# A change to a kernel

A Trainium2 kernel in raw Bass. Each change is traced through the code before it is run; then its result is given, and at the end why.

## The inputs

From the reference program:

~~~python
kernel_name = 'mk_adaln_d2_jaxref_r8_d86b5f'
~~~

The reference program's inputs, by name, type and shape:

~~~text
L0_attn_x: float32 [8, 512, 128]
L0_attn_w_qkv: float32 [384, 128]
L0_attn_w_out: float32 [128, 128]
L0_ffn_gate_kernel: float32 [128, 8]
L0_ffn_w0_kernel: float32 [8, 128, 256]
L0_ffn_w1_kernel: float32 [8, 128, 256]
L0_ffn_wo_kernel: float32 [8, 256, 128]
L0_c: float32 [8, 128]
L0_wmod: float32 [128, 768]
L1_attn_ln_g: float32 [128]
L1_attn_ln_b: float32 [128]
L1_attn_W_hidden: float32 [128, 512]
L1_attn_b_hidden: float32 [512]
L1_attn_W_qk: float32 [128, 256]
L1_attn_b_qk: float32 [256]
L1_attn_os_gamma: float32 [2, 256]
L1_attn_os_beta: float32 [2, 256]
L1_attn_W_out: float32 [256, 128]
L1_attn_b_out: float32 [128]
L1_ffn_w1: float32 [8, 128, 512]
L1_ffn_b1: float32 [8, 512]
L1_ffn_w2: float32 [8, 512, 128]
L1_ffn_b2: float32 [8, 128]
L1_c: float32 [8, 128]
L1_wmod: float32 [128, 768]
~~~

## The kernel

This version passes the check below. Parts that the changes do not touch are left out, as marked.

~~~python
import numpy as np
import concourse.bass as bass
from concourse import mybir
from contextlib import ExitStack
NB, S, D = 8, 512, 128
P = 128
NT = S // P
HEADS, HD = 16, 8
# ... lines 9 to 15 stand in the diff
QK = 256
HCH = 4
FCH = 4
EPS = 1e-5
HID_ORDER = (0, 2, 1, 3)
# ... lines 21 to 27 stand in the diff
    ("A", "mT"): [(g,) for g in range(1, GROUPS)],
    ("A", "mrow"): [(g,) for g in range(1, GROUPS)],
    ("A", "pvs"): [(g,) for g in range(GROUPS - 1)],
    ("A", "pvT"): [(g,) for g in range(GROUPS - 1)],
    ("A", "onorm"): [(g,) for g in range(GROUPS - 1)],
# ... lines 33 to 37 left out
    ("P", "rot"): [(n,) for n in range(4)],
    ("P", "split"): [(n,) for n in range(2)],
# ... lines 40 to 46 stand in the diff
    ("C", "qkz"): [(p,) for p in range(2)],
    ("C", "qks"): [(p,) for p in range(2)],
# ... lines 49 to 57 left out
SLOTS = {
# ... lines 59 to 67 left out
    ("P", "v"): dict(pe=(34.4,), act=(36.7,)),
    ("P", "split"): dict(pool=(31.1, 29.3), act=(30.9, 6.7)),
# ... lines 70 to 81 stand in the diff
    ("A", "mT"): dict(pe=(15.25, 15.86)),
    ("A", "mrow"): dict(sp=(94.95, 48.17), act=(15.1, 15.6)),
    ("A", "pvs"): dict(act=(15.8, 17.11)),
    ("A", "pvT"): dict(pe=(17.15, 17.09)),
    ("A", "onorm"): dict(dve=(17.15, 17.21)),
    ("A", "load"): dict(sp=(-104.1,)),
    ("A", "vcopy"): dict(pool=(-114.6,)),
    ("A", "wog"): dict(dve=(263.15,)),
# ... lines 90 to 151 left out
def order_of(engine):
    at = []
    for (stage, step), slots in SLOTS.items():
# ... lines 155 to 172 left out
}
PER_BATCH = {
# ... lines 175 to 184 stand in the diff
    "b_tanh": UNITS, "b_u": UNITS, "b_mu": UNITS, "b_down": 2 * NEX, "b_sc": 2 * NEX, "b_acc": NEX - 1, "b_t": 1,
    "b_x2": 1,
# ... lines 187 to 196 left out
def adaln_two_layers(nc, a, out):
# ... lines 198 to 201 left out
    AX = mybir.AxisListType.X
    ctx = ExitStack()
# ... lines 204 to 226 stand in the diff
        iota8 = sb("iota8", [P, NEX])
        wp_hi, wp_lo = sb("wp_hi", [P, 5, P], f32r), sb("wp_lo", [P, 5, P], f32r)
# ... lines 229 to 244 left out
        hp_hi, hp_lo = sb("hp_hi", [P, S], f32r), sb("hp_lo", [P, S], f32r)
        pmod = sb("pmod", [P, 2])
# ... lines 247 to 255 stand in the diff
        mpart = sb("mpart", [P, PARTS, 16], bf16)
        mrow = sb("mrow", [PARTS * 16, P], bf16)
        pvs, rsum, otok, x1 = sb("pvs", [P, S]), sb("rsum", [P, 16]), sb("otok", [P, NT, D]), sb("x1", [P, NT, D])
# ... lines 259 to 261 left out
        hb_hi, hb_lo = sb("hb_hi", [P, S], f32r), sb("hb_lo", [P, S], f32r)
# ... lines 263 to 280 left out
        vg = sb("vg", [P, 2, S])
# ... lines 282 to 284 left out
        uz, u2 = sb("uz", [P, S]), sb("u2", [P, S])
        hth, hz = u2, uz
        ea = u2[:, :].rearrange("p (n c) -> p n c", n=2)
        stats = {n: sb(f"stats_{n}", [P, NT, 6]) for n in "pbcd"}
        mv = {n: sb(f"mv_{n}", [P, NT, 2]) for n in "pbcd"}
# ... lines 290 to 296 stand in the diff
        s_c = ctx.enter_context(nc.semaphore("constants_loaded"))
        s_c2 = ctx.enter_context(nc.semaphore("late_constants_loaded"))
        s_sx = ctx.enter_context(nc.semaphore("setup_pe"))
        s_sv = ctx.enter_context(nc.semaphore("setup_vector"))
        s_sa = ctx.enter_context(nc.semaphore("setup_scalar"))
# ... lines 302 to 309 stand in the diff
        tanc = [acc[:, 2, 0:NB], acc[:, 3, 0:NB]]
        silc = [acc[:, 0, 64:64 + NB], acc[:, 1, 64:64 + NB]]
        wmod = [kq[:, 0, :, :].rearrange("p t n -> p (t n)")[:, 0:6 * D],
                kq[:, 1, :, :].rearrange("p t n -> p (t n)")[:, 0:6 * D]]
        mu_f = mu[:, :, :].rearrange("p a s -> p (a s)")
        modr = [mu_f[0:NB, L * 2 * S:L * 2 * S + 6 * D] for L in range(2)]
        modt = [scaled[0:NB, 0:2, :].rearrange("p t d -> p (t d)"), th[0:NB, 0:2 * D]]
        wqT, w2T = x2, hc
        x_d = a["L0_attn_x"].rearrange("b (t p) d -> b p t d", p=P)
        out_d = out.rearrange("b (t p) d -> b p t d", p=P)
        block = ctx.enter_context(nc.Block())
        def walk(eng, name, do, hooks, ready):
# ... lines 322 to 356 stand in the diff
            if not live:
                for s in {u[0] for u in seq}:
# ... lines 359 to 368 stand in the diff
            for wait in bank_waits(uses, b, stage, step, *args):
                after(eng, *wait)
# ... lines 371 to 377 left out
        def _(sp):
            count = [0, 0]
            def const(dst, src, late=0, **kw):
                sp.dma_start(dst, src, **kw).then_inc((s_c, s_c2)[late], 16)
                count[late] += 1
            for L in range(2):
                with nc.allow_non_contiguous_dma("column forms of small vectors"):
# ... lines 385 to 393 stand in the diff
            const(sinT[:, :], a["sinT"])
            assert count[0] == N_CONST, count[0]
            def late_loads():
                def const2(dst, src, **kw):
                    const(dst, src, 1, **kw)
                row = lambda name: a[name].rearrange("(o n) -> o n", o=1)
                const2(raw0.rearrange("p (e h) -> p e h", e=NEX), a["L0_ffn_w0_kernel"].rearrange("e p h -> p e h"))
                const2(raw1.rearrange("p (e h) -> p e h", e=NEX), a["L0_ffn_w1_kernel"].rearrange("e p h -> p e h"))
                const2(raw_h, a["L1_attn_W_hidden"])
                const2(bh[:, :], a["L1_attn_b_hidden"].rearrange("(c p) -> p c", p=P), allow_slow_non_contiguous=True)
                for n in range(2):
                    const2(gam[:, n, :], a["L1_attn_os_gamma"][n:n + 1, :].to_broadcast([P, QK]))
                    const2(bet[:, n, :], a["L1_attn_os_beta"][n:n + 1, :].to_broadcast([P, QK]))
# ... lines 407 to 410 left out
                const2(bqk[:, :], row("L1_attn_b_qk").to_broadcast([P, QK]))
                const2(ln_gb[:, 0:1], a["L1_attn_ln_g"].rearrange("(p o) -> p o", o=1))
                const2(ln_gb[:, 1:2], a["L1_attn_ln_b"].rearrange("(p o) -> p o", o=1))
                const2(wout[:, :, :], a["L1_attn_W_out"].rearrange("(c p) d -> p c d", p=P))
# ... lines 415 to 422 stand in the diff
                sp.dma_start(mod_d[L], modr[L]).then_inc(s_md, 16)
                sp.wait_ge(s_md, 16 * (L + 1))
# ... lines 425 to 430 left out
            def mod_cols(L, b, n):
                return mod_d[L, b, n * D:(n + 2) * D].rearrange("(n d) -> d n", d=D)
            def mod_row(L, b, n):
                return mod_d[L, b, n * D:(n + 1) * D].rearrange("(o d) -> o d", o=1).to_broadcast([P, D])
# ... lines 435 to 471 stand in the diff
                    .then_inc(sig["b_in"], 16)
                after_all(sp, ("b_x2", b - 1, 1))
                sp.dma_start(x1[:, :, :], x_d[b]).then_inc(sig["a_xin"], 16)
                sp.dma_start(gb0[:, :], mod_row(0, b, 5)).then_inc(sig["b_in"], 16)
            def c_load(b):
                after_all(sp, ("c_res", b - 1, 2))
                sp.dma_start(crow[:, :, :].rearrange("p n d -> p (n d)"), mod_d[1, b, 0:3 * D]
                             .rearrange("(o d) -> o d", o=1).to_broadcast([P, 3 * D])).then_inc(sig["c_in"], 16)
            def c_loadu(b):
                after_all(sp, ("c_u2", b - 1, FCH))
# ... lines 482 to 501 left out
            sp.wait_ge(sig["c_stored"], 16 * NB)
        @block.tensor
        def _(pe):
            pe.wait_ge(s_c, 16 * N_CONST)
            for n in range(4):
                last = nc.tensor.transpose(m0[:, n * P:(n + 1) * P], raw_qkv[:, n, :], ident[:, :])
            last.then_inc(s_sx, 1)
# ... lines 509 to 516 stand in the diff
                pe.wait_ge(s_sv, SV_SPLIT)
            def ready():
                pe.wait_ge(s_c2, 16 * N_LATE)
# ... lines 520 to 526 stand in the diff
                    bank_free(pe, uses, b, *step, *g)
                    for t in range(NT):
                        last = nc.tensor.transpose(bank_ap[:, t * P:(t + 1) * P], src[:, t, :], ident[:, :])
# ... lines 530 to 532 left out
            b_xT = transposes(m0, xbn, "b_xT", ("b_xn", 1), M0_USES, "B", "xT")
            c_xT = transposes(m1, xcn, "c_xT", ("c_xn2", 1), M1_USES, "C", "xT")
            c_xT3 = transposes(m1, xdn, "c_xT3", ("c_xn3", 1), M1_USES, "C", "xT3")
            oT_t = transposes(m0, otok, "a_oT", ("a_o", GROUPS), M0_USES, "B", "oT")
# ... lines 537 to 541 left out
            def v(b):
                bank_free(pe, M1_USES, b, "P", "v")
                for t in range(NT):
                    at = slice(t * P, (t + 1) * P)
# ... lines 546 to 556 stand in the diff
                    after_all(pe, ("a_mp", b, 4 * (g + 1)), *bank_waits(M0_USES, b, stage, "mT", g))
                    nc.tensor.transpose(m0[0:PARTS * 16, 0:P // 2].bitcast(bf16),
                                        mpart[:, :, :].rearrange("p n c -> p (n c)"),
# ... lines 560 to 580 stand in the diff
                    n = g[0] if g else GROUPS - 1
                    after(pe, "a_pvs", b, n + 1)
                    bank_free(pe, M0_USES, b, stage, step, *g)
                    for t in range(NT):
                        last = nc.tensor.transpose(m0[:, t * P:(t + 1) * P], pvs4[:, t, :], ident[:, :])
                    last.then_inc(sig["a_pvT"], 1)
                return run
            def y(b):
# ... lines 589 to 591 left out
                for t in range(NT):
                    at = slice(t * P, (t + 1) * P)
# ... lines 594 to 602 left out
            def w0(b, u):
                if u == 0:
                    after(pe, "b_lo", b, 1)
                at = slice(u * P, (u + 1) * P)
                after(pe, "b_u", b, u)
                mm3(w0p[:, :], e0_hi[:, at], e0_lo[:, at], hb_hi[:, :], hb_lo[:, :]).then_inc(sig["b_w0"], 1)
            def w1_(b, u):
                at = slice(u * P, (u + 1) * P)
                after(pe, "b_mu", b, u)
                mm3(w1p[:, :], e1_hi[:, at], e1_lo[:, at], hb_hi[:, :], hb_lo[:, :]).then_inc(sig["b_w1"], 1)
            def down(b, e, h):
                after(pe, "b_mu", b, 2 * e + 2)
                bank_free(pe, M0_USES, b, "B", "down", e, h)
                for t in range(2 * h, 2 * h + 2):
                    at = slice(t * P, (t + 1) * P)
# ... lines 618 to 621 left out
            def qk(b, p):
                after(pe, "c_nT", b, 1)
                bank_free(pe, M1_USES, b, "C", "qk", p)
                for n in range(2):
                    at = slice((2 * p + n) * P, (2 * p + n + 1) * P)
                    last = nc.tensor.matmul(m1[:, n * QK:(n + 1) * QK], nt[:, at], wqk[:, :], start=True, stop=True)
                last.then_inc(sig["c_qk"], 1)
            def hid(b, c):
                after(pe, "c_lo", b, 1)
                bank_free(pe, M1_USES, b, "C", "hid", c)
                at = slice(c * P, (c + 1) * P)
                mm3(m1[:, :], wh_hi[:, at], wh_lo[:, at], n_hi[:, :], n_lo[:, :]).then_inc(sig["c_hp"], 1)
# ... lines 634 to 642 left out
            def c_out(b):
# ... lines 644 to 646 left out
                for t in range(NT):
                    at = slice(t * P, (t + 1) * P)
# ... lines 649 to 651 left out
            def up(b, c):
# ... lines 653 to 656 left out
                at = slice(c * P, (c + 1) * P)
                nc.tensor.matmul(m1[:, :], w1[:, at], nt3, start=True, stop=True).then_inc(sig["c_up"], 1)
            def dn(b, h):
# ... lines 660 to 662 left out
                for t in range(2 * h, 2 * h + 2):
                    at = slice(t * P, (t + 1) * P)
# ... lines 665 to 668 left out
            walk(pe, "pe", {("P", "xT"): p_xT, ("P", "proj"): proj, ("P", "v"): v, ("P", "max"): smax,
                      ("P", "mT"): mT("P"),
                      ("A", "max"): smax, ("A", "mT"): mT("A"), ("A", "exp"): sexp, ("A", "pv"): pvm,
                      ("A", "pvT"): pvT("A", "pvT"), ("B", "pvlast"): lambda b: pvm(b, GROUPS - 1, NT - 1),
# ... lines 673 to 678 left out
        def _(act):
            act.wait_ge(s_c, 16 * N_CONST)
# ... lines 681 to 687 stand in the diff
                nc.scalar.activation(wh_hi[:, :], raw_h, ACT.Copy).then_inc(s_sa, 1)
                nc.scalar.activation(bhh[:, :], bh[:, :], ACT.Copy, scale=0.5).then_inc(s_sa, 1)
# ... lines 690 to 695 left out
            def copy_in(name, src, dst, wait, free):
                def run(b):
                    after(act, wait, b, 1)
                    after(act, free, b - 1, 1)
                    nc.scalar.activation(dst, src, ACT.Copy).then_inc(sig[name], 1)
                return run
            def modulate(name, src, dst, mod, wait, ready, rounded=None):
                shift, scale = mod
                def run(b):
                    after(act, wait, b, 1)
                    after(act, *ready(b))
                    nc.scalar.activation(dst, src, ACT.Identity, bias=shift, scale=scale).then_inc(sig[name], 1)
# ... lines 708 to 713 left out
            def normalise(key, src, dst, wait, name, free):
                def run(b):
                    after(act, wait, b, 1)
                    after(act, *free(b))
                    for t in range(NT):
                        last = nc.scalar.activation(dst[:, t, :], src[:, t, :], ACT.Identity,
                                                    bias=shift_n[key][:, t:t + 1], scale=rstd[key][:, t:t + 1])
                    last.then_inc(sig[name], 1)
# ... lines 722 to 736 stand in the diff
                nc.scalar.activation(pvs[:, :], pv[:, :], ACT.Copy).then_inc(sig["a_pvs"], 1)
# ... lines 738 to 741 left out
                    .then_inc(sig["p_vn"], 1)
# ... lines 743 to 749 stand in the diff
            def part1(b, n):
                after(act, "p_rem", b, n + 1)
                nc.scalar.activation(parts[:, 1, :], rem[:, :], ACT.Copy).then_inc(sig["p_part1"], 1)
            def route(b):
                after(act, "b_dif", b, 1)
                nc.scalar.activation(pw[:, 1, :, :], pw[:, 0, :, :], ACT.Exp).then_inc(sig["b_e2"], 1)
            def w0(b, u):
                after(act, "b_w0", b, u + 1)
                after(act, "b_u", b, u)
                nc.scalar.activation(th[:, :], w0p[:, :], ACT.Tanh, scale=0.5).then_inc(sig["b_tanh"], 1)
# ... lines 760 to 828 left out
        def _(dve):
            V = nc.vector
            done = [0]
            def link(ins):
                ins.then_inc(s_sv, 1)
                done[0] += 1
                dve.wait_ge(s_sv, done[0])
# ... lines 836 to 839 left out
            dve.wait_ge(s_c, 16 * N_CONST)
            link(V.tensor_copy(identb[:, :], ident[:, :]))
            dve.wait_ge(s_sa, 2)
            for L in range(2):
                link(V.scalar_tensor_tensor(out=tanc[L], in0=tanc[L], scalar=1.0, in1=rawc[L], op0=ALU.add,
                                            op1=ALU.mult))
                link(V.tensor_scalar(silc[L], tanc[L], 0.5, None, ALU.mult))
            assert done[0] == SV_SILU
            def mod_rows(L):
# ... lines 849 to 855 stand in the diff
                    gt, sg = r[:, n * D:(n + 1) * D], t[:, 0:D]
                    mg = t[:, D:2 * D]
                    link(V.tensor_scalar(sg, gt, 0.0, 2.0, ALU.is_ge, ALU.mult))
                    link(V.tensor_scalar(sg, sg, -1.0, None, ALU.add))
                    link(V.tensor_scalar(mg, gt, -1.0, None, ALU.mult))
                    link(V.tensor_tensor(mg, mg, gt, ALU.max))
                    link(V.tensor_scalar(mg, mg, 0.25, None, ALU.max))
                    link(V.tensor_tensor(gt, mg, sg, ALU.mult))
                assert done[0] == SV_MOD[L], (L, done[0])
            def split_weights():
                dve.wait_ge(s_sx, SX_END)
                mod_rows(0)
# ... lines 868 to 877 stand in the diff
                assert done[0] == SV_SPLIT, done[0]
            def late():
                mod_rows(1)
                dve.wait_ge(s_sa, SA_END)
                link(V.tensor_tensor(wh_lo[:, :], raw_h, as_f32(wh_hi[:, :]), ALU.subtract))
                link(V.tensor_tensor(e0_lo[:, :], raw0, as_f32(e0_hi[:, :]), ALU.subtract))
# ... lines 884 to 888 left out
            def norm_stats(key, src, wait, name):
# ... lines 890 to 912 left out
            def mparts(b, g):
# ... lines 914 to 921 left out
                after(dve, "a_mp", b, 4 * g + 3)
# ... lines 923 to 937 stand in the diff
                return b_[:, :].rearrange("p (t d) -> p t d", t=NT)
            def do_x1(b):
                after(dve, "a_y", b, 1)
                after(dve, "a_xin", b, 16)
                V.tensor_tensor(x1[:, :, :], bank_t(m0), x1[:, :, :], ALU.add).then_inc(sig["a_x1"], 1)
            def do_wog(b):
                after(dve, "a_in", b, 16)
                after(dve, "a_y", b - 1, 1)
                V.tensor_tensor(wog[:, :], wo0T[:, :], ga[:, :], ALU.mult).then_inc(sig["a_wog"], 1)
# ... lines 947 to 985 left out
            def w0(b, u):
                after(dve, "b_tanh", b, u + 1)
                after(dve, "b_down", b, max(2 * (u // 2 - 1), 0))
                V.scalar_tensor_tensor(out=mu[:, u % 4, :], in0=th[:, :], scalar=1.0, in1=w0p[:, :],
                                       op0=ALU.add, op1=ALU.mult).then_inc(sig["b_u"], 1)
            def w1_(b, u):
                after(dve, "b_w1", b, u + 1)
                after(dve, "b_u", b, u + 1)
                V.tensor_tensor(mu[:, u % 4, :], mu[:, u % 4, :], w1p[:, :], ALU.mult).then_inc(sig["b_mu"], 1)
            def do_x2(b):
                after(dve, "b_acc", b, NEX - 1)
                after(dve, "b_in", b, 32)
                V.tensor_tensor(acc[:, :, :], acc[:, :, :], over_t(gb0[:, :]), ALU.mult).then_inc(sig["b_t"], 1)
# ... lines 999 to 1001 left out
            def mod(b):
# ... lines 1003 to 1005 left out
                V.tensor_tensor(hc[:, :, :], xcn[:, :, :], over_t(crow[:, 1, :]), ALU.mult).then_inc(sig["c_m1"], 1)
                after(dve, "c_m1", b, 1)
                V.tensor_tensor(hc[:, :, :], hc[:, :, :], over_t(crow[:, 0, :]), ALU.add).then_inc(sig["c_h"], 1)
            def kgb(b, p):
# ... lines 1010 to 1012 left out
                at = slice(2 * p, 2 * p + 2)
                V.tensor_tensor(kq[:, 1, at, :], qz[:, :, :], gam[:, 1, :].unsqueeze(1).to_broadcast([P, 2, QK]),
                                ALU.mult).then_inc(sig["c_gk"], 1)
# ... lines 1016 to 1018 left out
            def qkz(b, p):
# ... lines 1020 to 1024 left out
                V.tensor_tensor(qz[:, :, :], m1[:, :].rearrange("p (n c) -> p n c", n=2),
                                bqk[:, :].unsqueeze(1).to_broadcast([P, 2, QK]), ALU.add).then_inc(sig["c_qz"], 1)
            def qks(b, p):
                after(dve, "c_qt", b, p + 1)
                V.scalar_tensor_tensor(out=qz[:, :, :], in0=qt[:, :, :], scalar=1.0, in1=qz[:, :, :], op0=ALU.add,
                                       op1=ALU.mult).then_inc(sig["c_qs"], 1)
            def hids(b, c):
# ... lines 1032 to 1036 left out
                V.scalar_tensor_tensor(out=sil[n % 2], in0=hth[:, :], scalar=1.0, in1=hz[:, :], op0=ALU.add,
                                       op1=ALU.mult).then_inc(sig["c_hs"], 1)
                if n % 2:
                    after(dve, "c_hs", b, n + 1)
                    after(dve, "c_o", b - 1, 1)
                    V.tensor_tensor(vg[:, n // 2, :], sil[0], sil[1], ALU.mult).then_inc(sig["c_vg"], 1)
            def simmax(b):
# ... lines 1044 to 1047 left out
                V.tensor_scalar(cst[:, 1, :], cst[:, 0, :], 1.0 / S, None, ALU.mult).then_inc(sig["c_nms"], 1)
            def simsum(b):
                after(dve, "c_ea", b, 2)
                V.reciprocal(cst[:, 3, :], cst[:, 2, :]).then_inc(sig["c_r"], 1)
# ... lines 1052 to 1061 left out
            def res(b):
# ... lines 1063 to 1069 left out
                V.tensor_tensor(tc[:, :, :], tc[:, :, :], over_t(crow[:, 2, :]), ALU.mult).then_inc(sig["c_res"], 1)
# ... lines 1071 to 1073 left out
            def upa(b, c):
                after(dve, "c_u2", b, c + 1)
                V.scalar_tensor_tensor(out=u2[:, :], in0=u2[:, :], scalar=1.0, in1=uz[:, :], op0=ALU.add,
                                       op1=ALU.mult).then_inc(sig["c_ub"], 1)
            def upg(b, c):
                after(dve, "c_ut", b, c + 1)
                V.scalar_tensor_tensor(out=gl[:, c, :], in0=u2[:, :], scalar=1.0, in1=uz[:, :], op0=ALU.add,
                                       op1=ALU.mult).then_inc(sig["c_gl"], 1)
            def fin(b, h):
                after(dve, "c_dn", b, h + 1)
                t = slice(2 * h, 2 * h + 2)
                V.scalar_tensor_tensor(out=tc3[:, t, :], in0=bank_t(m1)[:, t, :], scalar=0.5,
                                       in1=b2[:, :].unsqueeze(1).to_broadcast([P, 2, D]),
                                       op0=ALU.mult, op1=ALU.add).then_inc(sig["c_y1"], 1)
# ... lines 1088 to 1108 left out
        def _(pool):
            G = nc.gpsimd
            pool.wait_ge(s_c, 16 * N_CONST)
            def ready():
                pool.wait_ge(s_sa, SA_END)
                G.tensor_tensor(e1_lo[:, :], raw1, as_f32(e1_hi[:, :]), ALU.subtract).then_inc(s_sg, 1)
# ... lines 1115 to 1118 left out
            def deviation(key, wait, eps, name, nm):
                def run(b):
                    after_all(pool, (wait, b, 1))
# ... lines 1122 to 1131 left out
            def lower(src, hi_, dst, wait, name):
                def run(b):
                    after(pool, wait, b, 1)
                    G.tensor_tensor(dst[:, :], src, as_f32(hi_[:, :]), ALU.subtract).then_inc(sig[name], 1)
# ... lines 1136 to 1140 left out
            def split2(b, n):
                after(pool, "p_part0", b, n + 1)
                G.tensor_tensor(rem[:, :], rem[:, :], parts[:, 0, :], ALU.subtract).then_inc(sig["p_rem"], 1)
            def split3(b, n):
                after(pool, "p_part1", b, n + 1)
                G.tensor_tensor(parts[:, 2, :], rem[:, :], parts[:, 1, :], ALU.subtract).then_inc(sig["p_part2"], 1)
# ... lines 1147 to 1152 left out
            def qgb(b, p):
# ... lines 1154 to 1156 left out
                at = slice(2 * p, 2 * p + 2)
                G.tensor_tensor(kq[:, 0, at, :], qz[:, :, :], gam[:, 0, :].unsqueeze(1).to_broadcast([P, 2, QK]),
                                ALU.mult).then_inc(sig["c_g"], 1)
# ... lines 1160 to 1179 left out
N_CONST, N_LATE = 12, 17
# ... lines 1181 to 1188 left out
PER_BATCH.update({n + "s": 1 for n in ("p_mv", "b_mv", "c_mv", "c_mv2", "c_mv3", "b_top")})
_INS = ['L0_attn_x', 'L0_attn_w_qkv', 'L0_attn_w_out', 'L0_ffn_gate_kernel', 'L0_ffn_w0_kernel', 'L0_ffn_w1_kernel',
# ... lines 1191 to 1193 left out
def shape_constants():
    ids = np.arange(HD // 2, dtype=np.float32)
# ... lines 1196 to 1202 stand in the diff
def kernel(**inputs):
    import concourse.bacc as bacc
    from concourse.bass_utils import run_bass_kernel_spmd
    nc = bacc.Bacc("TRN2", target_bir_lowering=False, num_devices=1)
    arrays, args = {}, {}
    given = {name: np.ascontiguousarray(inputs[name]) for name in _INS}
    for name, value in {**given, **shape_constants()}.items():
        arrays[f"in_{name}"] = value
        args[name] = nc.dram_tensor(f"in_{name}", value.shape, mybir.dt.from_np(value.dtype), kind="ExternalInput").ap()
# ... lines 1212 to 1215 left out
~~~

## The check

Each version is built for the chip and then run in the instruction-level simulator with its race detector on. The run must end, and the outputs must be finite and agree with the reference within bounds. A version can fail by a data race, a semaphore race, a deadlock, NaN or inf, wrong values, a read of memory that it has not written, or a refusal by the build. The simulator fills memory that was never written with NaN and refuses most reads of bytes that still belong to an earlier tile.

## Change 1, to the kernel above

~~~diff
--- before.py
+++ after.py
@@ -9,7 +9,11 @@
 GH = 4
 GROUPS = HEADS // GH
 PARTS = 3
-STACK = HD * PARTS * PARTS
+PAIRS = HEADS // 2
+GP = GH // 2
+PRODUCTS = ((0, 0), (1, 0), (2, 0), (0, 1), (1, 1), (0, 2))
+STACK = HD * len(PRODUCTS)
+HALF = 64
 NEX, HID = 8, 256
 HALVES = HID // P
 UNITS = NEX * HALVES
@@ -21,7 +25,7 @@
 GELU_C, GELU_A = 0.7978845608028654, 0.044715
 LAG = {"P": -1, "A": 0, "B": 1, "C": 2}
 INSTANCES = {
-    ("A", "exp"): [(g, kt, j) for g in range(GROUPS) for kt in range(NT) for j in range(GH)],
+    ("A", "exp"): [(g, kt, j) for g in range(GROUPS) for kt in range(NT) for j in range(GP)],
     ("A", "max"): [(g, n) for g in range(1, GROUPS) for n in range(16)],
     ("A", "pv"): [(g, kt) for g in range(GROUPS) for kt in range(NT)][:-1],
     ("A", "mparts"): [(g,) for g in range(1, GROUPS)],
@@ -40,7 +44,6 @@
     ("P", "split2"): [(n,) for n in range(2)],
     ("P", "split3"): [(n,) for n in range(2)],
     ("P", "store"): [(n,) for n in range(2)],
-    ("P", "stack"): [(g,) for g in range(GROUPS)],
     ("P", "max"): [(0, n) for n in range(16)],
     ("P", "mparts"): [(0,)], ("P", "mT"): [(0,)], ("P", "mrow"): [(0,)],
     ("C", "qk"): [(p,) for p in range(2)],
@@ -70,12 +73,12 @@
     ("P", "split2"): dict(pool=(39.05, 26.12), act=(31.9, 9.61)),
     ("P", "split3"): dict(pool=(58.8, 36.75)),
     ("P", "store"): dict(sp=(178.95, 1.26)),
-    ("P", "stack"): dict(sp=(183.6, 27.82)),
+    ("P", "stack"): dict(sp=(183.6,)),
     ("P", "max"): dict(pe=(46.4, 1.01), dve=(46.4, 0.96)),
     ("P", "mparts"): dict(dve=(67.35,)),
     ("P", "mT"): dict(pe=(216.5,)),
     ("P", "mrow"): dict(sp=(262.25,), act=(170.45,)),
-    ("A", "exp"): dict(pe=(-0.3, 1.03), act=(-0.2, 1.03)),
+    ("A", "exp"): dict(pe=(-0.3, 2.06), act=(-0.2, 2.06)),
     ("A", "max"): dict(pe=(-0.9, 1), dve=(-0.7, 0.99)),
     ("A", "pv"): dict(pe=(3.6, 4.15)),
     ("A", "mparts"): dict(dve=(15.1, 15.46)),
@@ -175,10 +178,10 @@
     "p_nm": 1, "b_nm": 1, "c_nm1": 1, "c_nm2": 1, "c_nm3": 1,
     "p_in": 16, "p_inm": 16, "p_mv": 1, "p_eps": 2, "p_rstd": 1, "p_xn": 1, "p_xT": 1, "p_hT": 1, "p_hi": 1, "p_lo": 1,
     "p_proj": 4, "p_rot": 4, "p_v": 1, "p_vn": 1, "p_sum": 2, "p_part0": 2, "p_rem": 2, "p_part1": 2, "p_part2": 2,
-    "p_stored0": 16, "p_stored1": 16 * PARTS, "p_stack0": 32, "p_stack1": 32, "p_stack2": 32, "p_stack3": 32,
+    "p_stored0": 16 * PARTS, "p_stored1": 16 * PARTS, "p_stack": 64,
     "a_in": 16, "a_xin": 16, "a_wog": 1, "a_vc": 1, "a_smf": 64, "a_max": 64, "a_mp": 4 * GROUPS, "a_mT": GROUPS,
     "a_mrow": GROUPS,
-    "a_row": 16 * PARTS * GROUPS, "a_sef": 64, "a_exp": 64, "a_pv": 16, "a_pvs": GROUPS, "a_pvT": GROUPS,
+    "a_row": 32 * PARTS * GROUPS, "a_sef": 32, "a_exp": 32, "a_pv": 16, "a_pvs": GROUPS, "a_pvT": GROUPS,
     "a_rc": GROUPS, "a_o": GROUPS, "a_oT": 1, "a_ot": 1, "a_y": 1, "a_x1": 1,
     "b_in": 32, "b_mv": 1, "b_eps": 2, "b_rstd": 1, "b_xn": 1, "b_xT": 1, "b_hT": 1, "b_hi": 1, "b_lo": 1,
     "b_gate": 1, "b_lg": 1, "b_top": 1, "b_dif": 1, "b_e2": 1, "b_route": 7, "b_w0": UNITS, "b_w1": UNITS,
@@ -204,23 +207,18 @@
     with ctx:
         def sb(name, shape, dtype=f32):
             return ctx.enter_context(nc.sbuf_tensor(name, shape, dtype))
-        def bank(name):
-            return ctx.enter_context(nc.psum_tensor(name, [P, 512], f32))
+        def bank(name, n=1):
+            return ctx.enter_context(nc.psum_tensor(name, [P, 512 * n], f32))
         sig = {name: ctx.enter_context(nc.semaphore(name)) for name in PER_BATCH}
         def after(eng, name, b, k):
             value = b * PER_BATCH[name] + k
-            if isinstance(value, int) and value <= 0:
-                return
-            eng.wait_ge(sig[name], value)
+            if value > 0:
+                eng.wait_ge(sig[name], value)
         def after_all(eng, *waits):
-            counts = [(sig[name], b * PER_BATCH[name] + k) for name, b, k in waits]
-            counts = [(s, v if isinstance(v, int) else eng.to_reg(v)) for s, v in counts
-                      if not isinstance(v, int) or v > 0]
-            eng.wait_ge(s_c, 16 * N_CONST)
-            for s, v in counts:
-                eng.wait_ge(s, v)
+            for name, b, k in waits:
+                after(eng, name, b, k)
         mod_d = nc.dram_tensor("mod_d", [2, NB, 6 * D], f32).ap()
-        parts_d = nc.dram_tensor("parts_d", [2, HEADS, HD, PARTS, PARTS, S], bf16).ap()
+        parts_d = nc.dram_tensor("parts_d", [2, STACK, 2, PAIRS * S], bf16).ap()
         cosT, sinT = sb("cosT", [P, S]), sb("sinT", [P, S])
         ident, identb = sb("ident", [P, P]), sb("identb", [P, P], bf16)
         nhalf = sb("nhalf", [P, NT])
@@ -247,9 +245,9 @@
         rot1, rot2, rem = sb("rot1", [P, S]), sb("rot2", [P, S]), sb("rem", [P, S])
         parts = sb("parts", [P, PARTS, S], bf16)
         vtok = sb("vtok", [P, NT, D])
-        qs, ks = sb("qs", [STACK + PARTS, HEADS, S], bf16), sb("ks", [STACK + PARTS, HEADS, S], bf16)
+        qs, ks = sb("qs", [P, 2, PAIRS, S], bf16), sb("ks", [P, 2, PAIRS, S], bf16)
         vaug = sb("vaug", [P, NT, HEADS, 32])
-        probs = sb("probs", [P, 2, GH, S])
+        probs = sb("probs", [P, 2, GP, 2, S])
         ga = sb("ga", [P, D])
         wog = ga
         negmax, mrem = sb("negmax", [P, 2, 16]), sb("mrem", [P, 16])
@@ -290,7 +288,7 @@
         rstd = {n: sb(f"rstd_{n}", [P, NT]) for n in "pbcd"}
         shift_n = {n: sb(f"shift_{n}", [P, NT]) for n in "pbcd"}
         sm = bank("scores_for_max")
-        se = [bank("scores0"), bank("scores1")]
+        se = bank("scores", 2)
         pv = bank("weighted_values")
         w0p, w1p = bank("expert_gate"), bank("expert_up")
         m0, m1 = bank("shared_ab"), bank("shared_pc")
@@ -302,8 +300,8 @@
         s_sg = ctx.enter_context(nc.semaphore("setup_gpsimd"))
         s_md = ctx.enter_context(nc.semaphore("mod_stored"))
         s_ones = ctx.enter_context(nc.semaphore("ones_rows_loaded"))
-        raw0 = probs[:, :, :, :].rearrange("p a g s -> p (a g s)")[:, 0:2048]
-        raw1 = probs[:, :, :, :].rearrange("p a g s -> p (a g s)")[:, 2048:4096]
+        raw0 = probs[:, 0, :, :, :].rearrange("p g m s -> p (g m s)")
+        raw1 = probs[:, 1, :, :, :].rearrange("p g m s -> p (g m s)")
         raw_qkv = x1
         raw_h = otok[:, :, :].rearrange("p t d -> p (t d)")
         rawc = [acc[:, 0, 0:NB], acc[:, 1, 0:NB]]
@@ -322,35 +320,21 @@
             begin = min(LAG.values())
             order, todo = order_of(name), dict(hooks)
             assert set(do) == {(stage, step) for stage, step, _ in order}
-            def iteration(i, live):
-                at = {s: i - LAG[s] for s in live}
+            for i in range(begin, NB + max(LAG.values())):
                 for stage, step, args in order:
-                    if stage in live:
-                        if i is begin and (stage, step) in todo:
+                    if 0 <= i - LAG[stage] < NB:
+                        if i == begin and (stage, step) in todo:
                             todo.pop((stage, step))()
-                        do[stage, step](at[stage], *args)
-                if i is begin:
+                        do[stage, step](i - LAG[stage], *args)
+                if i == begin:
                     ready()
-            def alive(i):
-                return [s for s in LAG if 0 <= i - LAG[s] < NB]
-            first = max(LAG.values()) + 1
-            last = NB + min(LAG.values())
-            for i in range(begin, first):
-                iteration(i, alive(i))
-            with eng.Fori(first, last) as i:
-                iteration(i, list(LAG))
-            for i in range(last, NB + max(LAG.values())):
-                iteration(i, alive(i))
         def bank_waits(uses, b, stage, step, *args):
             waits = []
             seq = [(s, n, g) for s, n, g in order_of("pe") if (s, n) in uses]
             at = seq.index((stage, step, args))
             i = b + LAG[stage]
             before = seq[:at]
-            if not isinstance(i, int):
-                live = [before[-1]] if before else []
-            else:
-                live = [u for u in before if 0 <= i - LAG[u[0]] < NB][-1:]
+            live = [u for u in before if 0 <= i - LAG[u[0]] < NB][-1:]
             for s, n, g in live:
                 name, count = uses[s, n]
                 waits.append((name, i - LAG[s], count(*g)))
@@ -359,10 +343,9 @@
                     prior = [u for u in seq if u[0] == s][-1]
                     name, count = uses[s, prior[1]]
                     pb = i - 1 - LAG[s]
-                    if isinstance(pb, int) and not 0 <= pb < NB:
-                        if pb < 0:
-                            continue
-                        pb = NB - 1
+                    if pb < 0:
+                        continue
+                    pb = min(pb, NB - 1)
                     waits.append((name, pb, count(*prior[2])))
             return waits
         def bank_free(eng, uses, b, stage, step, *args):
@@ -385,9 +368,10 @@
                     const(rawc[L], a[f"L{L}_c"].rearrange("b d -> d b"), allow_slow_non_contiguous=True)
                 const(wmod[L], a[f"L{L}_wmod"])
             const(ident[:, :], a["ident"])
-            rows = a["L0_attn_w_qkv"].rearrange("(h c d) i -> c h d i", c=3, d=HD)
-            for c in range(3):
+            rows = a["L0_attn_w_qkv"].rearrange("(h c d) i -> c d h i", c=3, d=HD)
+            for c in range(2):
                 const(raw_qkv[:, c, :], rows[c])
+            const(raw_qkv[:, 2, :], a["L0_attn_w_qkv"].rearrange("(h c d) i -> c h d i", c=3, d=HD)[2])
             const(raw_qkv[:, 3, :], a["L0_attn_w_out"])
             const(nhalf[:, :], a["nhalf"])
             const(cosT[:, :], a["cosT"])
@@ -415,8 +399,11 @@
                 const2(bout[:, :], row("L1_attn_b_out").to_broadcast([P, D]))
                 assert count[1] == N_LATE, count[1]
                 sp.wait_ge(s_sv, SV_ONES)
-                for n in range(PARTS):
-                    sp.dma_start(ks[STACK + n:STACK + n + 1, :, :], parts[0:HEADS, n, :]).then_inc(s_ones, 16)
+                for m in range(2):
+                    for n in range(PARTS):
+                        at = HALF * m + STACK + n
+                        sp.dma_start(ks[at:at + 1, :, :, :].rearrange("o c p s -> o (c p) s"), parts[0:2 * PAIRS, n, :])\
+                            .then_inc(s_ones, 16)
                 mod_store(0)
             def mod_store(L):
                 sp.wait_ge(s_sv, SV_MOD[L])
@@ -435,37 +422,38 @@
             def p_load(b):
                 after_all(sp, ("p_lo", b - 1, 1))
                 sp.dma_start(xp[:, :, :], x_d[b]).then_inc(sig["p_in"], 16)
-                if isinstance(b, int) and b == 0:
+                if b == 0:
                     late_loads()
                 after_all(sp, ("p_hT", b - 1, 1))
                 sp.dma_start(pmod[:, :], mod_cols(0, b, 0), allow_slow_non_contiguous=True)\
                     .then_inc(sig["p_inm"], 16)
             def p_store(b, which):
-                after_all(sp, ("p_part2", b, which + 1))
-                if which == 1:
-                    for n in range(PARTS):
-                        sp.dma_start(parts_d[1].rearrange("h d a b s -> (h d) a b s")[:, :, n, :],
-                                     parts[:, :, :]).then_inc(sig["p_stored1"], 16)
-                    return
-                after_all(sp, *((f"p_stack{g}", b - 1, 32) for g in range(GROUPS)))
-                sp.dma_start(parts_d[0].rearrange("h d a b s -> (h d) a b s"),
-                             parts[:, :, :].unsqueeze(1).to_broadcast([P, PARTS, PARTS, S]))\
-                    .then_inc(sig["p_stored0"], 16)
-            def p_stack(b, g):
-                after_all(sp, ("p_stored0", b, 16), ("p_stored1", b, 16 * PARTS), ("a_sef", b - 1, 16 * (g + 1)))
+                after_all(sp, ("p_part2", b, which + 1), ("p_stack", b - 1, 64))
+                for n in range(PARTS):
+                    at = (0, 3, 5, 6)[n:n + 2]
+                    dst = parts_d[which].rearrange("(c d) m (p s) -> (d m p) c s", d=HD, s=S)[:, at[0]:at[1], :]
+                    if which == 0:
+                        src = parts[:, 0:at[1] - at[0], :]
+                    else:
+                        src = parts[:, n:n + 1, :].to_broadcast([P, at[1] - at[0], S])
+                    sp.dma_start(dst, src).then_inc(sig[f"p_stored{which}"], 16)
+            def p_stack(b):
+                after_all(sp, ("p_stored0", b, 16 * PARTS), ("p_stored1", b, 16 * PARTS), ("a_sef", b - 2, 32))
                 for n, dst in enumerate((qs, ks)):
-                    sp.dma_start(dst[0:STACK, GH * g:GH * (g + 1), :],
-                                 parts_d[n, GH * g:GH * (g + 1)].rearrange("h d a b s -> (d a b) h s"))\
-                        .then_inc(sig[f"p_stack{g}"], 16)
+                    for m in range(2):
+                        sp.dma_start(dst[HALF * m:HALF * m + STACK, b % 2, :, :].rearrange("x p s -> x (p s)"),
+                                     parts_d[n, :, m, :]).then_inc(sig["p_stack"], 16)
             def a_load(b):
                 after_all(sp, ("a_y", b - 1, 1))
                 sp.dma_start(ga[:, :], mod_row(0, b, 2)).then_inc(sig["a_in"], 16)
             def mrow_out(b, g):
                 after_all(sp, ("a_mrow", b, g + 1))
-                for n in range(PARTS):
-                    sp.dma_start(qs[STACK + n:STACK + n + 1, GH * g:GH * (g + 1), :]
-                                 .rearrange("o h (t s) -> o (h t) s", s=P),
-                                 mrow[16 * n:16 * n + 16, :]).then_inc(sig["a_row"], 16)
+                for m in range(2):
+                    for n in range(PARTS):
+                        at = HALF * m + STACK + n
+                        sp.dma_start(qs[at:at + 1, b % 2, GP * g:GP * (g + 1), :]
+                                     .rearrange("o p (t s) -> o (p t) s", s=P),
+                                     mrow[16 * n + 8 * m:16 * n + 8 * m + 8, :]).then_inc(sig["a_row"], 16)
             def b_load(b):
                 after_all(sp, ("b_hT", b - 1, 1))
                 sp.dma_start(bmod[:, :], mod_cols(0, b, 3), allow_slow_non_contiguous=True)\
@@ -509,8 +497,9 @@
             pe.wait_ge(s_sv, SV_SILU)
             for L in range(2):
                 for half in range(2):
-                    dst = (w0p, w1p, se[0], se[1])[2 * L + half]
-                    last = nc.tensor.matmul(dst[0:NB, 0:3 * D], silc[L], wmod[L][:, half * 3 * D:(half + 1) * 3 * D],
+                    dst = (w0p[0:NB, 0:3 * D], w1p[0:NB, 0:3 * D], se[0:NB, 0:3 * D],
+                           se[0:NB, 512:512 + 3 * D])[2 * L + half]
+                    last = nc.tensor.matmul(dst, silc[L], wmod[L][:, half * 3 * D:(half + 1) * 3 * D],
                                             start=True, stop=True)
             last.then_inc(s_sx, 1)
             def weights_ready():
@@ -520,7 +509,7 @@
                 pe.wait_ge(s_sv, SV_END)
                 pe.wait_ge(s_sa, SA_END)
                 pe.wait_ge(s_sg, SG_END)
-                pe.wait_ge(s_ones, 16 * PARTS)
+                pe.wait_ge(s_ones, 32 * PARTS)
             def transposes(bank_ap, src, name, wait, uses, *step):
                 def run(b, *g):
                     after(pe, wait[0], b, wait[1] + (g[0] if g else 0))
@@ -546,11 +535,12 @@
                     last = mm3(m1[:, at], hp_hi[:, at], hp_lo[:, at], wp_hi[:, 4, :], wp_lo[:, 4, :])
                 last.then_inc(sig["p_v"], 1)
             def smax(b, g, n):
-                h, t = GH * g + n // NT, n % NT
-                if n == 0:
-                    after(pe, f"p_stack{g}", b, 32)
+                m, p, t = n // 8, GP * g + n // NT % GP, n % NT
+                if g == 0 and n == 0:
+                    after(pe, "p_stack", b, 64)
                 after(pe, "a_max", b, 16 * g + n)
-                nc.tensor.matmul(sm[:, :], qs[0:STACK, h, t * P:(t + 1) * P], ks[0:STACK, h, :],
+                at = slice(HALF * m, HALF * m + STACK)
+                nc.tensor.matmul(sm[:, :], qs[at, b % 2, p, t * P:(t + 1) * P], ks[at, b % 2, p, :],
                                  start=True, stop=True).then_inc(sig["a_smf"], 1)
             def mT(stage):
                 def run(b, g):
@@ -560,21 +550,24 @@
                                         identb[:, :]).then_inc(sig["a_mT"], 1)
                 return run
             def sexp(b, g, kt, j):
-                n = 16 * g + 4 * kt + j
-                if n % 16 == 0:
-                    after(pe, "a_row", b, 16 * PARTS * (g + 1))
-                after(pe, "a_exp", b, max(n - 1, 0))
-                h = GH * g + j
-                nc.tensor.matmul(se[n % 2][:, :], ks[:, h, kt * P:(kt + 1) * P], qs[:, h, :],
-                                 start=True, stop=True).then_inc(sig["a_sef"], 1)
+                n = 8 * g + 2 * kt + j
+                if n % 8 == 0:
+                    after(pe, "a_row", b, 32 * PARTS * (g + 1))
+                after(pe, "a_exp", b, n)
+                p = GP * g + j
+                for m in range(2):
+                    at = slice(HALF * m, HALF * m + STACK + PARTS)
+                    last = nc.tensor.matmul(se[:, 512 * m:512 * (m + 1)], ks[at, b % 2, p, kt * P:(kt + 1) * P],
+                                            qs[at, b % 2, p, :], start=True, stop=True)
+                last.then_inc(sig["a_sef"], 1)
             def pvm(b, g, kt):
                 if kt == 0:
                     after(pe, "a_pvs", b, g)
                     after(pe, "a_vc", b, 1)
-                after(pe, "a_exp", b, 16 * g + 4 * kt + 4)
+                after(pe, "a_exp", b, 8 * g + 2 * kt + 2)
                 for j in range(GH):
-                    last = nc.tensor.matmul(pv[32 * j:32 * j + 32, :], vaug[:, kt, GH * g + j, :],
-                                            probs[:, kt % 2, j, :], start=(kt == 0), stop=(kt == NT - 1))
+                    last = nc.tensor.matmul(pv[32 * j:32 * j + 32, :], vaug[:, kt, PAIRS * (j // 2) + GP * g + j % 2, :],
+                                            probs[:, kt % 2, j % 2, j // 2, :], start=(kt == 0), stop=(kt == NT - 1))
                 last.then_inc(sig["a_pv"], 1)
             def pvT(stage, step):
                 def run(b, *g):
@@ -681,7 +674,7 @@
             for L in range(2):
                 nc.scalar.activation(tanc[L], rawc[L], ACT.Tanh, scale=0.5).then_inc(s_sa, 1)
             def late():
-                act.wait_ge(s_ones, 16 * PARTS)
+                act.wait_ge(s_ones, 32 * PARTS)
                 act.wait_ge(s_c2, 16 * N_LATE)
                 nc.scalar.activation(e0_hi[:, :], raw0, ACT.Copy).then_inc(s_sa, 1)
                 nc.scalar.activation(e1_hi[:, :], raw1, ACT.Copy).then_inc(s_sa, 1)
@@ -722,15 +715,16 @@
                 return run
             def mrow_in(b, g):
                 after(act, "a_mT", b, g + 1)
-                after(act, "a_row", b, 16 * PARTS * g)
+                after(act, "a_row", b, 32 * PARTS * g)
                 nc.scalar.activation(mrow[:, :], m0[0:PARTS * 16, 0:P // 2].bitcast(bf16), ACT.Copy)\
                     .then_inc(sig["a_mrow"], 1)
             def exp(b, g, kt, j):
-                n = 16 * g + 4 * kt + j
+                n = 8 * g + 2 * kt + j
                 after(act, "a_sef", b, n + 1)
                 if j == 0:
                     after(act, "a_pv", b, max(4 * g + kt - 1, 0))
-                nc.scalar.activation(probs[:, kt % 2, j, :], se[n % 2][:, :], ACT.Exp).then_inc(sig["a_exp"], 1)
+                nc.scalar.activation(probs[:, kt % 2, j, :, :].rearrange("p m s -> p (m s)"), se[:, :], ACT.Exp)\
+                    .then_inc(sig["a_exp"], 1)
             def pvcopy(b, g=GROUPS - 1):
                 after(act, "a_pv", b, NT * (g + 1))
                 after(act, "a_pvT", b, g)
@@ -743,7 +737,7 @@
             def part0(b, n):
                 after(act, "p_sum", b, n + 1)
                 if n == 1:
-                    after(act, "p_stored0", b, 16)
+                    after(act, "p_stored0", b, 16 * PARTS)
                 else:
                     after(act, "p_stored1", b - 1, 16 * PARTS)
                 nc.scalar.activation(parts[:, 0, :], rem[:, :], ACT.Copy).then_inc(sig["p_part0"], 1)
@@ -849,7 +843,8 @@
                 r, t = modr[L], modt[L]
                 for half in range(2):
                     link(V.tensor_copy(r[:, half * 3 * D:(half + 1) * 3 * D],
-                                       (w0p, w1p, se[0], se[1])[2 * L + half][0:NB, 0:3 * D]))
+                                       (w0p[0:NB, 0:3 * D], w1p[0:NB, 0:3 * D], se[0:NB, 0:3 * D],
+                                        se[0:NB, 512:512 + 3 * D])[2 * L + half]))
                 for n in (1, 4):
                     link(V.tensor_scalar(r[:, n * D:(n + 1) * D], r[:, n * D:(n + 1) * D], 1.0, None, ALU.add))
                 for n in (2, 5):
@@ -868,10 +863,10 @@
                 link(V.tensor_copy(wqT[:, :, :].rearrange("p n c -> p (n c)"), m0[:, :]))
                 link(V.tensor_copy(wo0T[:, :], wqT[:, 3, :]))
                 for n in range(2):
-                    pair = wqT[:, n, :].rearrange("p (i two) -> p i two", two=2)
-                    turned = w2T[:, n, :].rearrange("p (i two) -> p i two", two=2)
-                    link(V.tensor_scalar(turned[:, :, 0:1], pair[:, :, 1:2], -1.0, None, ALU.mult))
-                    link(V.tensor_copy(turned[:, :, 1:2], pair[:, :, 0:1]))
+                    pair = wqT[:, n, :].rearrange("p (i two h) -> p i two h", two=2, h=HEADS)
+                    turned = w2T[:, n, :].rearrange("p (i two h) -> p i two h", two=2, h=HEADS)
+                    link(V.tensor_scalar(turned[:, :, 0, :], pair[:, :, 1, :], -1.0, None, ALU.mult))
+                    link(V.tensor_copy(turned[:, :, 1, :], pair[:, :, 0, :]))
                 for n, src in enumerate((wqT[:, 0, :], w2T[:, 0, :], wqT[:, 1, :], w2T[:, 1, :], wqT[:, 2, :])):
                     link(V.tensor_copy(wp_hi[:, n, :], src))
                     link(V.tensor_tensor(wp_lo[:, n, :], src, as_f32(wp_hi[:, n, :]), ALU.subtract))
@@ -923,15 +918,15 @@
                 V.tensor_tensor(mpart[:, 2, :], mrem[:, :], mpart[:, 1, :], ALU.subtract).then_inc(sig["a_mp"], 1)
             def onorm(b, g=GROUPS - 1):
                 after(dve, "a_pvT", b, g + 1)
-                got = m0[:, :].rearrange("p (t j c) -> p t j c", t=NT, j=GH)
-                r = rsum[:, :].rearrange("p (t j o) -> p t j o", t=NT, j=GH)
-                V.reciprocal(r, got[:, :, :, HD:HD + 1]).then_inc(sig["a_rc"], 1)
+                got = m0[:, :].rearrange("p (x c) -> p x c", c=32)
+                r = rsum[:, :].rearrange("p (x o) -> p x o", o=1)
+                V.reciprocal(r, got[:, :, HD:HD + 1]).then_inc(sig["a_rc"], 1)
                 after(dve, "a_rc", b, g + 1)
                 if g == 0:
                     after(dve, "a_oT", b - 1, 1)
-                V.tensor_tensor(otok[:, :, GH * HD * g:GH * HD * (g + 1)].rearrange("p t (j d) -> p t j d", j=GH),
-                                got[:, :, :, 0:HD], r.to_broadcast([P, NT, GH, HD]), ALU.mult)\
-                    .then_inc(sig["a_o"], 1)
+                V.tensor_tensor(otok[:, :, :].rearrange("p t (m x) -> p (t m) x", m=2)[:, :, 16 * g:16 * g + 16],
+                                got[:, :, 0:HD].rearrange("p (y j) d -> p y j d", j=GP),
+                                r.to_broadcast([P, 4 * NT, HD]), ALU.mult).then_inc(sig["a_o"], 1)
             def over_t(row):
                 return row.unsqueeze(1).to_broadcast([P, NT, D])
             def bank_t(b_):
@@ -1196,7 +1191,7 @@
     theta = np.power(np.float32(10000.0), np.float32(2.0) * ids / np.float32(HD)).astype(np.float32)
     ang = (np.arange(S, dtype=np.float32)[:, None] / theta).astype(np.float32)
     rows = [np.repeat(f(ang).astype(np.float32), 2, axis=1).T for f in (np.cos, np.sin)]
-    cosT, sinT = (np.ascontiguousarray(np.tile(r, (HEADS, 1))) for r in rows)
+    cosT, sinT = (np.ascontiguousarray(np.repeat(r, HEADS, axis=0)) for r in rows)
     return {"cosT": cosT, "sinT": sinT, "ident": np.eye(P, dtype=np.float32),
             "nhalf": np.full((P, NT), -0.5, np.float32),
             "iota8": np.tile(np.arange(NEX, dtype=np.float32), (P, 1))}
~~~

### Trace

1. Inventory of the diff, in order.
- Constants: six `PRODUCTS`, `STACK` 72 → 48, `PAIRS` 8, `GP` 2, `HALF` 64.
- Instances and slots: `exp` 64 → 32 per batch, `stack` 4 → 1.
- `PER_BATCH`: `p_stored0` 48, one `p_stack` 64, `a_row` 384, `a_sef` and `a_exp` 32.
- `after`, `after_all`: integer only, and the wait on `s_c` is gone.
- Memory: `parts_d`, `qs`, `ks`, `probs` reshaped; `se` is one tensor of two banks; `raw0`, `raw1` restated.
- `walk`, `bank_waits`: `Fori` unrolled.
- sp: q/k row order, ones rows, `p_store`, `p_stack`, `mrow_out`.
- pe: setup outputs, `smax`, `sexp`, `pvm`.
- act: `exp`, wait counts. dve: setup reads, rotary pairing, `onorm`. Host: cos/sin order.

2. Space. `qs` per partition was 16*512*2 = 16384 B and is now 2*8*512*2 = 16384 B; `ks` likewise. `probs` stays 2*2*2*512*4 = 16384 B. PSUM: `sm` 1, `se` 2, `pv` 1, `w0p` and `w1p` 2, `m0` and `m1` 2, so 8 banks. It fits.

3. Weight order. `rows` is now `c d h i`, so q/k rows are d*16+h. The pairing `"p (i two h)"` with h=16 turns d=2i against 2i+1, and `np.repeat(r, HEADS, axis=0)` puts angle d at rows 16d to 16d+15. V stays (h d) through its own line, as `w_out` needs. Constant loads: 4+1+2+1+1+3 = 12 = `N_CONST`.

4. `p_store`. In `parts_d[which]` the strides are d 8192, m 4096, p 512, so `(d m p)` merges into 128 rows of stride 512, with row d*16 + head and head = 8m+p. The c stride is 65536. For n=0,1,2 the ranges are 0:3, 3:5, 5:6. The q side stores parts 0,1,2 / 0,1 / 0 and the k side 0,0,0 / 1,1 / 2, which is exactly `PRODUCTS`. The omitted products are the smallest, (1,2), (2,1) and (2,2), around 2^-27 relative for bf16 thirds. No value fault arises.

5. DRAM reuse. Does a store of b overwrite rows still being stacked for b-1? `("p_stack", b - 1, 64)` counts all four reads at full value. The stack waits for both `p_stored` totals of 48. `part0` for n=1 waits 48 of `p_stored0`, and n=0 waits 48 of the previous `p_stored1`, so `parts` is not rewritten early either. All waits are full multiples, with no later increment able to stand in.

6. Double buffer. `p_stack(2)` writes slot 0 and waits `a_sef` at 0*32+32, the last score of batch 0. Its `smax` reads precede that, since `sexp` of a group needs `a_row`, which comes from that group's maxima. `mrow_out(2,0)` follows `smax(2,0,*)`, which waited for `p_stack` 2*64+64, hence also after those reads. `p_stack(0)` and `p_stack(1)` need no wait.

7. Ones rows. Targets are 48..50 and 112..114 in both slots; `"o c p s -> o (c p) s"` is 16 rows against `parts[0:16, n, :]`. Six DMAs give 96 = `32 * PARTS`, waited for in pe `ready` and act `late`. `p_stack` writes 0..47 and 64..111, leaving them intact. `sexp` reads 51 rows per half, all written; rows 51..63 are never read.

8. Max rows. n = 8m + 4(pair) + t in `smax`. `mrow[16n+8m : +8]` is (pair, t) for part n, half m, and fills `GP*g : GP*(g+1)` in that order. Six DMAs give 96 per group and 384 per batch. `mrow_in(g)` waits `96*g` before overwriting `mrow`, and that also keeps group g+1 from counting toward group g's wait.

9. Score banks. `sexp` writes two row tiles (starts 0 and 64) at once. The Trainium skill's PSUM page warns against two row tiles in one bank × quadrant; here the outputs are columns 0:512 and 512:1024, different banks. In `smax` n=7 uses start 0 and n=8 start 64 into one `sm`, but `after(pe, "a_max", b, 16 * g + n)` puts a completed read between them. `sexp` n waits `a_exp` n, so ACT has finished with both banks. Only `last` increments `a_sef`; the TensorE page states that matmuls complete in program order, so m=0 is covered.

10. ACT reads 1024 columns over two banks. The advanced details page says trn2 allows one instruction to read several PSUM banks. Output and input are both [P, 1024].

11. `probs`. For K = 4g+kt, the exp at j=0 waits `a_pv` K-1, so pv K-2, the last reader of that slot, is done. pv K waits 2K+2. Head `8*(j//2)+2g+j%2` matches `probs[.., j%2, j//2]`. Correct at K=0, 2 and 15 (a_exp 32).

12. Is there a deadlock from the engine orders? pe: `sexp` 8 at 16.18 follows mT at 15.25; 16 at 32.66 follows 31.11; 24 at 49.14 follows 46.97. act: `mrow` g=2 and exp 15 tie at 30.70. If mrow is first, it waits for mT at 31.11; pe before that has sexp 15, needing only a_exp 15 (exps 0..14), and pv 6, needing 14. No cycle. `smax` P at 46.4 needs `p_stack(b+1)`; on sp, of the mrow_out steps only g=1 and g=2 at 94.95 and 143.12 precede it, from mT at 15.25 and 31.11. The stack itself needs `a_sef` of an earlier iteration. ACT's part1 at 41.5 follows exp 20, whose score is at 40.9 on pe, below 46.4. The remaining P chain lies partly in left-out lines.

13. Removed `s_c` wait. pe, act, dve and pool wait for `s_c` themselves. On sp, `p_load(0)` writes `xp` and the visible late loads write `probs`, `otok` and others, none of which are the targets `x1`, `kq`, `acc` of constants. The ones copy follows `SV_ONES`, incremented by dve. The x1 load belongs to stage B, iteration 1, well after waits that follow from pe work. Some late destinations are left out.

14. `Fori` gone. `i` is an integer, `b % 2` is a number, and `bank_waits` keeps the last live user or the previous iteration's last users, with pb capped at 7. Same waits as the old edges.

15. `raw0` and `raw1` are the same bytes as before. First exp follows `sexp`, and pe `ready` holds `SV_END`, `SA_END`, `SG_END`. Setup scores in `se` are read before `SV_END` too.

16. `onorm`. `m0` index x = 4t+2m+jp. The output `(t m)` with columns 16g..16g+15 is 64m+16g+8jp+d, the right head. Order of elements: out [P,8,16], in0 [P,8,2,8], in1 [P,16,8], each 128 elements in the same order. Does the unequal grouping get refused? Each pattern has at most three free dims, as the hardware form permits, and in0's (y j) has uniform stride 32. The Trainium skill does not say that shapes must match beyond the count. This stays an open builder question, with no printed line refusing it.

17. Weighing: no ordering, count, index or bank fault was found. The riskiest new access is the paired row-tile write into `se`, closed by `se[:, 512 * m:512 * (m + 1)]` and `after(pe, "a_exp", b, n)`. The residual risk is a build refusal at the mixed shapes of `onorm`. The forecast is that the version will pass.

Verdict before the run: it passes the check (chance of passing: 72 in 100).

### Result

The version passed the check.

## Why change 1 passed

A near version failed with a semaphore race:

~~~text
SemaphoreRace: Activation (I-6583) waits for semaphore $124 p_stored0 >= 16, which can be met by SP (I-94) (incremented it to 16) and also by SP (I-96) (incremented it to 48): on hardware the wait may pass after either.
~~~

From that version to this one:

~~~diff
--- before.py
+++ after.py
@@ -738,5 +738,5 @@
                 after(act, "p_sum", b, n + 1)
                 if n == 1:
-                    after(act, "p_stored0", b, 16)
+                    after(act, "p_stored0", b, 16 * PARTS)
                 else:
                     after(act, "p_stored1", b - 1, 16 * PARTS)
~~~

The easiest place to break is the reuse of `parts`. Before the change, the store of `which == 0` was a single DMA that added 16, so `after(act, "p_stored0", b, 16)` was a full wait. `p_store` now issues three DMAs that read `parts`, each with `.then_inc(sig[f"p_stored{which}"], 16)`, so `p_stored0` grows by 48 per batch. `part0` with n == 1 then overwrites `parts[:, 0, :]`, which all three stores of `which == 0` read, for n = 0, 1 and 2.

The line that keeps it right is `after(act, "p_stored0", b, 16 * PARTS)`: 48 is reached only when every store has landed. The near version differs only there, with 16. Its message names that wait and two SP increments, one reaching 16 and one reaching 48, either of which can meet it. The message gives the ambiguity. That the activation could then overwrite data a store still has to read follows from the code.

The Trainium skill's page on DMA descriptors says that DMAs sharing a semaphore can fill each other's count, and that completion is not FIFO per issuing engine. A wait of 16 after three DMAs therefore identifies no particular one. The rule comes from that page and from the message. `p_stack` and the n == 0 branch wait for 48 as well.

On a chip. No chip run of this version is shown, and a pass in the simulator leaves that open.

The trace in hindsight. The forecast was right. Step 5 decided it: "`part0` for n=1 waits 48 of `p_stored0`", which is the full batch total of three DMAs of 16, though the step does not spell out that sum. Step 8 does the same for `a_row`, 6 × 16 = 96 per group. The pass settles the open builder question of step 16: the mixed shapes of `onorm` were accepted, and the values agreed within the bounds. Steps 12 and 13 rested partly on left-out lines, the remaining P chain and some late destinations; the run showed no deadlock or race there.

To carry over. When one DMA is split into several on the same semaphore, with nothing ordering one's completion after another's, recount the per-batch total and raise every wait that guards reuse of the source or destination to the full sum, including waits on other engines.
